# A change to a kernel

A Trainium2 kernel in raw Bass. Each change is traced through the code before it is run; then its result is given, and at the end why.

## The inputs

From the reference program:

~~~python
kernel_name = 'mk_prb_d1_jaxref_r4_2d5e0e'
~~~

The reference program's inputs, by name, type and shape:

~~~text
L0_attn_x: float32 [2, 2048, 512]
L0_attn_Wq: float32 [16, 32, 32]
L0_attn_Wdkv: float32 [16, 128, 32]
L0_attn_Wuk: float32 [16, 128, 32]
L0_attn_Wuv: float32 [16, 128, 32]
L0_attn_ln_g: float32 [16, 128]
L0_attn_ln_b: float32 [16, 128]
L0_attn_Wo_h: float32 [16, 32, 32]
L0_attn_Wo: float32 [512, 512]
L0_attn_bo: float32 [512]
L0_ffn_gate_w: float32 [512, 8]
L0_ffn_gate_b: float32 [8]
L0_ffn_expert_w: float32 [8, 512, 512]
L0_ffn_expert_b: float32 [8, 512]
~~~

## The kernel

This version passes the check below. Parts that the changes do not touch are left out, as marked.

~~~python
import numpy as np
import concourse.bass as bass
from concourse import mybir
from contextlib import ExitStack
def layer_kernel(nc, x, Wq, Wdkv, Wuk, Wuv, ln_g, ln_b, Wo_h, Wo, bo,
                 gate_w, gate_b, expert_w, expert_b, out):
    f32, f16, u32, i32 = mybir.dt.float32, mybir.dt.float16, mybir.dt.uint32, mybir.dt.int32
    ALU, ACT, AX = mybir.AluOpType, mybir.ActivationFunctionType, mybir.AxisListType.X
    ds = bass.ds
    B, S, E = x.shape
    H, L, HD = Wdkv.shape
    NE = gate_w.shape[1]
    P = 128
    KB = E // P
    HK = P // HD
    CH = 512
    CT = CH // P
    NC = S // CH
    ST = S // P
    BH = B * H
    V1 = HD + 1
    SCALE = 1.0 / float(L) ** 0.5
    WS = 256.0
    TOP = 2
    NT = B * ST
    HPB = P // HD
    PT = -(-(NT * TOP + NE - 1) // 2) * 2
    MS = 64.0
    AHEAD_G = 4
    LOWEST = -3.0e38
    FAR = 32768.0
    EPS = 1e-5
    q_dram = nc.dram_tensor("q_pieces", (2, BH * HD, S), f16, kind="Internal").ap()
    k_dram = nc.dram_tensor("k_pieces", (2, BH * HD, S), f16, kind="Internal").ap()
    v_dram = nc.dram_tensor("v_rows", (BH, P, ST, V1), f32, kind="Internal").ap()
    xn_dram = nc.dram_tensor("xn_rows", (NT * P, 2 * E), f16, kind="Internal").ap()
    id_dram = nc.dram_tensor("token_of_place", (P * PT, 1), u32, kind="Internal").ap()
    den_dram = nc.dram_tensor("denominators", (BH, 2, S), f32, kind="Internal").ap()
    inv_dram = nc.dram_tensor("inverses", (BH, S), f32, kind="Internal").ap()
    comb_dram = nc.dram_tensor("output_pieces", (P, 2 * KB * E), f16, kind="Internal").ap()
    y_dram = nc.dram_tensor("expert_rows", (PT * P, E), f32, kind="Internal").ap()
    ctx = ExitStack()
    with ctx:
        def sb(name, shape, dt):
            return ctx.enter_context(nc.sbuf_tensor(name, shape, dt))
        def sem(name):
            return ctx.enter_context(nc.semaphore(name))
# ... lines 48 to 76 left out
        def carve(arena):
            at = [0]
            def take(n, dt=f32):
                w = n if dt == f32 else n // 2
                a = arena[:, at[0]:at[0] + w]
                at[0] += w
                assert at[0] <= arena.shape[1], at[0]
                return a if dt == f32 else a.bitcast(dt)
            return take
# ... lines 86 to 127 left out
        idxf = sb("idxf", [P, CT, 8], f32)
        attnT = arena1[:, :].bitcast(f16).rearrange("p (g c z q) -> p g c z q", g=BH // HPB, c=NC, z=2)
        tB = carve(arena2)
        probs = [tB(2 * CH) for _ in range(4)]
        q_st = [tB(S, f16) for _ in range(2)]
        k_st = [tB(S, f16) for _ in range(2)]
        v_sb = [tB(ST * V1).rearrange("p (j f) -> p j f", j=ST) for _ in range(2)]
        ot = [tB(CH) for _ in range(2)]
        PMS = NC
        TR = 32
        pm = sb("pm", [P, NC, CT, PMS], f32)
        mx = sb("mx", [P, NC, CT], f32)
        mx16 = sb("mx16", [P, NC, TR], f16)
        mxT = sb("mxT", [P, NC, TR], f16)
        rest = comb_hl[:, :, :, :].rearrange("p a k e -> p (a k e)")
        sums_a, sums_b = ([rest.bitcast(f32)[:, (2 * half + w) * CH:(2 * half + w + 1) * CH] for w in range(2)] for half in range(2))
        inv = bv_bc[:, 0:CH]
        o_st = sb("o_st", [P, 2, CH], f16)
        den = sb("den", [P, 2, S // P], f32)
        rden = sb("rden", [P, S // P], f32)
        tR = carve(arena1)
        r_m16 = tR(NT * NE, f16)
        r_in, r_tot, r_incl, r_slot, r_tmp = (tR(NT * NE) for _ in range(5))
        r_n, r_tiles, r_cum, r_base = (tR(NE) for _ in range(4))
        r_int = tR(NT * TOP).bitcast(i32)
# ... lines 153 to 161 left out
        OUT_RING = 8
# ... lines 163 to 167 left out
        PS = ctx.enter_context(nc.psum_tensor("PS", [P, 8, CH], f32))
        OUT_SEMS = [f"{name}{q}" for name in ("xc_in", "out_done", "yg_in") for q in range(OUT_RING)]
# ... lines 170 to 182 left out
        def linker(engine, semaphore, base=0):
            n = [0]
            def link(ins):
                n[0] += 1
                ins.then_inc(semaphore, 1)
                engine.wait_ge(semaphore, count(base + n[0]))
            return link, n
        START = 4
        FROM_ZERO = ["id_zero", "id_done", "ids_in", "xg_in0", "xg_in1", "xg_in2", "xg_in3"] + OUT_SEMS[-OUT_RING:]
        def count(n):
            return n + START
        def start(engine, part):
            for semaphore in [s[name] for name in s if name not in FROM_ZERO][part::5]:
                engine.sem_inc(semaphore, START)
        def wait_stored(engine):
            for h in range(2):
                engine.wait_ge(s[f"q_out{h}"], count(16 * 2 * B * NC))
                engine.wait_ge(s[f"k_out{h}"], count(16 * 2 * B * NC))
                engine.wait_ge(s[f"x_out{h}"], count(16 * B * NC))
                engine.wait_ge(s[f"v_out{h}"], count(16 * NC))
# ... lines 203 to 215 left out
        PER_IT = B * CT
        def ahead_tile(i, p, o, more):
            q = p + o
            if q < 0 or (q >= PER_IT and not more):
                return None
            ii = i + q // PER_IT
            q %= PER_IT
            return ii * PER_IT + q, q // CT, q % CT, ii
        def run_tiles(engine, step):
            for p in range(-ROWS_AHEAD, 0):
                step(0, p, True)
            with engine.Fori(0, NC - 1) as i:
                for p in range(PER_IT):
                    step(i, p, True)
            for p in range(PER_IT):
                step(NC - 1, p, False)
        QUERIES_AHEAD, TURN_AHEAD, ROWS_AHEAD = 2, 3, 4
        def head_units():
            units = []
            for c in range(NC):
                d0 = CT * c
                if c == 0:
                    own = [(c, 0, (CH, CH), CH, True), (c, 2, (2 * P, P), 2 * P, True)]
                    units += own
                    continue
                full = [(c, j, (CH, CH), CH, False) for j in range(0, d0, 2)]
                diag = [(c, d0, (CH, CH - P), CH, True), (c, d0 + 2, (2 * P, P), 2 * P, True)]
                units += full[:-1] + diag + full[-1:]
            return units
        UNITS = head_units()
        NU = len(UNITS)
        LAST = {max(k for k, un in enumerate(UNITS) if un[0] == c): c for c in range(NC)}
        FIRST = {min(k for k, un in enumerate(UNITS) if un[0] == c): c for c in range(NC)}
        PIECES = [(i, p, min(CH, P * (i + 1) - CH * p)) for i in range(ST) for p in range(i // CT + 1)]
        NP_ = len(PIECES)
        PV_LAG, ROW_LAG = 2, 2
        S1_FROM = 8
        MOVE_LAG, DEN_LAG, ADD_LAG, REC_LAG, INV_LAG, BACK_LAG = (PV_LAG + d for d in (1, 3, 4, 6, 7, 9))
        MUL_LAG, HI_LAG, LO_LAG, KEEP_LAG = (PV_LAG + d for d in (12, 13, 14, 15))
        HEAD_END = NU - 1
        OT_OUT = 16 * 4 * NC // 2
        SPLIT = (13, 14, 15)
        LEAD = range(KEEP_LAG + 1)
        SPAN = range(KEEP_LAG + 1, 2 * NU + KEEP_LAG + 1)
        SPAN4 = range(KEEP_LAG + 1, HPB * NU + KEEP_LAG + 1)
        assert KEEP_LAG < NU
        DIAG = {k: d for d, k in enumerate(k for k, un in enumerate(UNITS) if un[4])}
        ND = len(DIAG)
        def parts(k):
            c, j, (wa, wb), off, _m = UNITS[k]
            return [(0, wa), (1, wb)] if off == CH else [(0, off + wb)]
        EXPS_TO = [sum(len(parts(q)) for q in range(k + 1)) for k in range(NU)]
        NX = EXPS_TO[-1]
        S2_RING, S1_RING = 3, 3
        assert NX % S2_RING == 0
        def exps(it, kk):
            u, k = divmod(kk, NU)
            return (it * 2 + u) * NX + EXPS_TO[k]
        def s2_bank(k, x):
            return 3 + (EXPS_TO[k] - len(parts(k)) + x) % S2_RING
        S1_BANK = [n % S1_RING for n in range(NP_ - 1)] + [1]
        S1_BACK = [min(d for d in range(1, NP_) if S1_BANK[n - d] == S1_BANK[n]) for n in range(NP_)]
        COLS = [0]
        for un in UNITS:
            COLS.append(COLS[-1] + sum(un[2]))
        BY_SLOT = [NP_ * cols // COLS[-1] for cols in COLS]
        EARLY = NP_ - BY_SLOT[S1_FROM]
        def slot_pieces(k):
            return [divmod(n + EARLY, NP_) for n in range(BY_SLOT[k], BY_SLOT[k + 1])]
        CHUNK_END = {max(n for n, pc in enumerate(PIECES) if pc[0] // CT == c): c for c in range(NC)}
        @block.sync
        def _(sp):
# ... lines 288 to 298 left out
            def step(i, p, more):
                at = ahead_tile(i, p, ROWS_AHEAD - 1, more)
                if at and at[2] == CT - 1 and more:
                    n, u, tl, ii = at
                    sp.wait_ge(s["xn_done"], count(n + 1))
                    sp.dma_start(x_in[u], x_v[u][:, ds((ii + 1) * CT, CT), :]).then_inc(s[f"x_in{u}"], 16)
                at = ahead_tile(i, p, 0, more)
                if at and at[2] % 2:
# ... lines 307 to 309 left out
                    for z, a in enumerate((k_hi, k_lo)):
                        sp.dma_start(k_v[z][u][:, :, ds(ii * CH + h * 2 * P, 2 * P)],
                                     a[:, :, h * 2 * P:(h + 1) * 2 * P]).then_inc(s[f"k_out{h}"], 16)
                    if tl == CT - 1:
                        sp.wait_ge(s["v_done"], count(n + 1))
                        sp.dma_start(v_v[u][:, :, ds(ii * (CT * V1), CT * V1)],
                                     v_st[u].rearrange("p h t f -> p h (t f)")).then_inc(s[f"v_out{u}"], 16)
                at = ahead_tile(i, p, ROWS_AHEAD, more)
                if at and at[2] % 2:
                    n, u, tl, ii = at
                    h = tl // 2
                    sp.wait_ge(s["xl_done"], count(n + 1))
                    sp.dma_start(xn_v[u][:, ds(ii * CT + h * 2, 2), :],
                                 x16[:, h * 2:h * 2 + 2].rearrange("p t z c -> p t (z c)")).then_inc(s[f"x_out{h}"], 16)
                at = ahead_tile(i, p, QUERIES_AHEAD, more)
                if at and at[2] % 2:
# ... lines 326 to 328 left out
                    for z, a in enumerate((q_hi, q_lo)):
                        sp.dma_start(q_v[z][u][:, :, ds(ii * CH + h * 2 * P, 2 * P)],
                                     a[:, :, h * 2 * P:(h + 1) * 2 * P]).then_inc(s[f"q_out{h}"], 16)
            run_tiles(sp, step)
            wait_stored(sp)
            def load_head(bh, u):
                for st, dram, order in ((q_st[u], q_dram, (0, 0, 1)), (k_st[u], k_dram, (0, 1, 0))):
                    for g, z in enumerate(order):
                        sp.dma_start(st[HD * g:HD * (g + 1), :], dram[z][ds(bh * HD, HD), :]).then_inc(s[f"ld{u}"], 16)
                sp.dma_start(v_sb[u], v_dram[ds(bh, 1), :, :, :].rearrange("o r j f -> (o r) j f")).then_inc(s[f"ld{u}"], 16)
            def max_row(sh, w, c):
                sp.wait_ge(s["mx_done"], count(sh * NC + c + 1))
                sp.sem_inc(s["row_at"], 1)
                for b in range(P // TR):
                    sp.dma_start(q_st[w][3 * HD:3 * HD + 1, c * CH:(c + 1) * CH].rearrange("o (r b i) -> o b r i", r=CT, i=TR)[:, b],
                                 mxT[TR * b:TR * b + CT, c, :]).then_inc(s[f"row_in{c}"], 16)
            def ot_moves(hd, u, c):
                o = ot[c % 2]
                sp.wait_ge(s["ot_done"], count(hd * NC + c + 1))
                sp.sem_inc(s["move_at"], 1)
                if c == 0:
                    sp.wait_ge(s["mul_done"], count(hd - 1))
                sp.sem_inc(s["move_at"], 1)
                r = slice(HD * c, HD * (c + 1))
                sp.dma_start(sums_a[u][r, :], o[0:HD, :]).then_inc(s[f"ot_out{c % 2}"], 16)
                sp.dma_start(sums_b[u][r, :], o[2 * HD:3 * HD, :]).then_inc(s[f"ot_out{c % 2}"], 16)
                for a in range(2):
                    sp.dma_start(den_dram[ds(hd, 1), a, c * CH:(c + 1) * CH],
                                 o[2 * HD * a + HD:2 * HD * a + V1, :]).then_inc(s[f"ot_out{c % 2}"], 16)
            def heads(j, more, span):
                for kk in span:
                    w, k = divmod(kk, NU)
                    hd, u = j * HPB + w, w % 2
                    if k == MOVE_LAG and w > 0 and (w < HPB - 1 or more):
                        sp.wait_ge(s["pv_done"], count(hd * NU))
                        sp.sem_inc(s["move_at"], 1)
                        load_head(hd + 1, 1 - u)
                    if k == MOVE_LAG + 1 and (w < HPB or more):
                        sp.wait_ge(s["stage_free"], count(hd))
                        sp.sem_inc(s["move_at"], 1)
                        sp.dma_start(stage, ew_v[:, ds(hd, 1), :].rearrange("p n o -> p (n o)")).then_inc(s["stage_in"], 16)
                    hk = kk - MOVE_LAG
                    if 0 <= hk and (hk < HPB * NU or more) and hk % NU in LAST:
                        ot_moves(j * HPB + hk // NU, hk // NU % 2, LAST[hk % NU])
                    hk = kk - ROW_LAG
                    if 0 <= hk and (hk < HPB * NU or more):
                        for ahead, n in slot_pieces(hk % NU):
                            if n in CHUNK_END and (hk // NU + ahead < HPB or more):
                                max_row(j * HPB + hk // NU + ahead, (hk // NU + ahead) % 2, CHUNK_END[n])
                    hk = kk - DEN_LAG
                    if 0 <= hk and hk % NU == HEAD_END:
                        hd = j * HPB + hk // NU
                        for par in range(2):
                            sp.wait_ge(s[f"ot_out{par}"], count((hd + 1) * OT_OUT))
                            sp.sem_inc(s["move_at"], 1)
                        sp.wait_ge(s["rden_done"], count(hd))
                        sp.sem_inc(s["move_at"], 1)
                        sp.dma_start(den[:], den_dram[ds(hd, 1)].rearrange("o a (p f) -> p (o a) f", p=P)).then_inc(s["den_in"], 16)
                    hk = kk - INV_LAG
                    if 0 <= hk and hk % NU == HEAD_END:
                        hd = j * HPB + hk // NU
                        sp.wait_ge(s["rden_done"], count(hd + 1))
                        sp.sem_inc(s["move_at"], 1)
                        sp.dma_start(inv_dram[ds(hd, 1)].rearrange("o (p f) -> (o p) f", p=P), rden[:]).then_inc(s["inv_out"], 16)
                    hk = kk - BACK_LAG
                    if 0 <= hk and hk % NU == HEAD_END:
                        hd = j * HPB + hk // NU
                        sp.wait_ge(s["inv_out"], count((hd + 1) * 16))
                        sp.sem_inc(s["move_at"], 1)
                        sp.wait_ge(s["o_lo_done"], count(hd))
                        sp.sem_inc(s["move_at"], 1)
                        for c in range(NC):
                            sp.dma_start(inv[HD * c:HD * (c + 1), :],
                                         inv_dram[ds(hd, 1), c * CH:(c + 1) * CH].to_broadcast([HD, CH])).then_inc(s["inv_in"], 16)
                    hk = kk - KEEP_LAG
                    if 0 <= hk and hk % NU == HEAD_END:
                        w, hd = hk // NU, j * HPB + hk // NU
                        sp.wait_ge(s["o_lo_done"], count(hd + 1))
                        sp.sem_inc(s["move_at"], 1)
                        for c in range(NC):
                            sp.dma_start(attnT[HD * w:HD * (w + 1), ds(j, 1), c].rearrange("p o z q -> p (o z) q"),
                                         o_st[HD * c:HD * (c + 1)]).then_inc(s["o_out"], 16)
            load_head(0, 0)
            load_head(1, 1)
            for c in range(NC - 1):
                max_row(0, 0, c)
            heads(0, True, LEAD)
            with sp.Fori(0, BH // HPB - 1) as j:
                heads(j, True, SPAN4)
            heads(BH // HPB - 1, False, SPAN4)
            def residual(m, q):
                sp.dma_start(xc[q], xc_v[q % B][ds(m * (OUT_RING // B) + q // B, 1)].rearrange("t p d -> (t p) d")
                             ).then_inc(s[f"xc_in{q}"], 16)
            def result(m, q):
                sp.wait_ge(s["acc_done"], count(m * OUT_RING + q + 1))
                sp.sem_inc(s["move_at"], 1)
                sp.dma_start(out_v[q % B][ds(m * (OUT_RING // B) + q // B, 1)].rearrange("t p d -> (t p) d"), acc[q]
                             ).then_inc(s[f"out_done{q}"], 16)
            sp.wait_ge(s["o_out"], count(16 * NC * BH))
            sp.dma_start(rest, comb_dram).then_inc(s["comb_in"], 16)
            for q in range(OUT_RING):
                residual(0, q)
            with sp.Fori(0, PT // 2) as i:
                for u in range(2):
                    sp.wait_ge(s["y_done"], count(i * 2 + u + 1))
                    sp.dma_start(y_dram[ds((i * 2 + u) * P, P), :], y_sb[u]).then_inc(s[f"y_st{u}"], 16)
            with sp.Fori(0, NT // OUT_RING - 1) as m:
                for q in range(OUT_RING):
# ... lines 437 to 443 left out
        def _(pool):
# ... lines 445 to 472 left out
            def step(i, p, more):
# ... lines 474 to 479 left out
                if at:
# ... lines 481 to 483 left out
                    g.tensor_tensor(xr[tl % 2].rearrange("p (h d) -> p h d", h=H), xn[:, tl, :].rearrange("p (h d) -> p h d", h=H),
                                    rs[tl % 2][:].unsqueeze(2).to_broadcast([P, H, HD]), ALU.mult).then_inc(s["xr_done"], 1)
            assert CT == KB
            run_tiles(pool, step)
# ... lines 488 to 490 left out
            def write_id(n):
                k, i = n % TOP, n // TOP
                g.indirect_dma_start(out=id_dram, out_offset=bass.IndirectOffsetOnAxis(ap=place_at[:, k, i:i + 1], axis=0),
                                     in_=token_id[:, i:i + 1], in_offset=None).then_inc(s["id_done"], 16)
            nought = g.to_reg(0.0)
            def mask(it, kk):
                c, j, _w, off, _m = UNITS[kk % NU]
                pool.wait_ge(s["exp_done"], count(exps(it, kk)))
                pool.sem_inc(s["mask_at"], 1)
                both = probs[kk % 4][:, 0:2 * off].rearrange("p (a s) -> p a s", a=2)
                wm, step = (2 * P, -P) if (c, j) == (0, 0) else (P, 0)
                g.affine_select(out=both[:, :, 0:wm], in_=both[:, :, 0:wm], compare_op=ALU.is_ge, fill=nought, base=0,
                                pattern=[[step, 2], [1, wm]], channel_multiplier=-1).then_inc(s["mask_done"], 1)
            def add_halves(hd, u):
                for par in range(2):
                    pool.wait_ge(s[f"ot_out{par}"], count((hd + 1) * OT_OUT))
                pool.sem_inc(s["sum_at"], 1)
                g.tensor_tensor(sums_a[u], sums_a[u], sums_b[u], ALU.add).then_inc(s["sum_done"], 1)
            def low_part(hd):
                pool.wait_ge(s["o_hi_done"], count(hd + 1))
                pool.sem_inc(s["lo_at"], 1)
                g.tensor_tensor(o_st[:, 1], inv, o_st[:, 0], ALU.subtract).then_inc(s["o_lo_done"], 1)
            def split(it, kk):
                u, k = divmod(kk, NU)
                n = it * 2 + u
                hi, lo = (w[:, ds(n, 1), :].rearrange("p n o -> p (n o)") for w in (w_hi_v, w_lo_v))
                if k == SPLIT[0]:
                    pool.wait_ge(s["stage_in"], count((n + 1) * 16))
                    g.tensor_tensor(hi, stage, ws_col[:].to_broadcast([P, E]), ALU.mult)
                if k == SPLIT[1]:
                    g.tensor_tensor(stage, stage, ws_col[:].to_broadcast([P, E]), ALU.mult).then_inc(s["scaled"], 1)
                if k == SPLIT[2]:
                    pool.wait_ge(s["scaled"], count(n + 1))
                    g.tensor_tensor(lo, stage, hi, ALU.subtract).then_inc(s["stage_free"], 1)
            def heads(it, more, span, ids_from):
                for n, kk in enumerate(span):
                    if (kk < 2 * NU or more) and kk % NU in SPLIT:
                        split(it, kk)
                    if (kk < 2 * NU or more) and kk % NU in DIAG:
                        mask(it, kk)
                    hk = kk - ADD_LAG
                    if 0 <= hk and hk % NU == HEAD_END:
                        add_halves(it * 2 + hk // NU, hk // NU)
                    hk = kk - LO_LAG
                    if 0 <= hk and hk % NU == HEAD_END:
                        low_part(it * 2 + hk // NU)
                    if ids_from is not None and ids_from + n < TOP * NT:
                        write_id(ids_from + n)
# ... lines 539 to 548 left out
            pool.wait_ge(s["ids_in"], 16)
            pool.wait_ge(s["stage_free"], count(BH))
            def gathers(i, first):
                for q in range(AHEAD_G):
                    n = i * AHEAD_G + q
                    if first and q == 1:
                        pool.wait_ge(s["pv_done"], count(NU * BH))
                    pool.wait_ge(s["gt_ps"], count(n - AHEAD_G + 1))
                    g.tensor_copy(cur_id[:, q:q + 1], ids[:, ds(n, 1)]).then_inc(s["cur_done"], 1)
                    pool.wait_ge(s["cur_done"], count(n + 1))
                    pool.sem_inc(s["gather_at"], 1)
                    g.indirect_dma_start(out=x_g[q], out_offset=None, in_=xn_dram,
                                         in_offset=bass.IndirectOffsetOnAxis(ap=cur_id[:, q:q + 1], axis=0)
                                         ).then_inc(s[f"xg_in{q}"], 16)
# ... lines 563 to 576 left out
        def _(act):
# ... lines 578 to 592 left out
            def spread(chunk, u):
                act.wait_ge(s["mv_done"], count(chunk + 1))
                a.activation(sd4[:], mv[:, u, :, 1], ACT.Sqrt, bias=eps[:]).then_inc(s["sd4_done"], 1)
# ... lines 596 to 644 left out
            act.wait_ge(s["comb_done"], count(KB))
            act.dma_start(comb_dram, rest).then_inc(s["comb_out"], 16)
            spread(0, 0)
            run_tiles(act, step)
            act.wait_ge(s["eb_in"], count(16))
            a.activation(eb_bc[:].rearrange("p e c -> p (e c)"), eb_bc[:].rearrange("p e c -> p (e c)"), ACT.Copy,
                         scale=1.0 / TOP).then_inc(s["eb_done"], 1)
            def heads(it, more, span):
                for kk in span:
                    hk = kk - HI_LAG
                    if 0 <= hk and hk % NU == HEAD_END:
                        hd = it * 2 + hk // NU
                        act.wait_ge(s["mul_done"], count(hd + 1))
                        act.wait_ge(s["o_out"], count(hd * (16 * NC)))
                        a.activation(o_st[:, 0], inv, ACT.Copy).then_inc(s["o_hi_done"], 1)
                    if kk < 2 * NU or more:
                        k = kk % NU
                        act.wait_ge(s["pv_done"], count(it * (2 * NU) + kk - 3))
                        for x, (a_, w) in enumerate(parts(k)):
                            act.wait_ge(s["s2_ps"], count(exps(it, kk) - len(parts(k)) + x + 1))
                            a.activation(probs[kk % 4][:, a_ * CH:a_ * CH + w], PS[:, s2_bank(k, x), 0:w], ACT.Exp,
                                         scale=SCALE).then_inc(s["exp_done"], 1)
                    pk = kk - PV_LAG
                    if 0 <= pk and (pk < 2 * NU or more) and pk % NU in LAST:
                        q = (pk // NU) * NC + LAST[pk % NU]
                        act.wait_ge(s["pv_done"], count(it * (2 * NU) + pk + 1))
                        act.wait_ge(s[f"ot_out{q % 2}"], count((it * NC + q // 2) * (16 * 4)))
                        a.activation(ot[q % 2][0:2 * HD + V1, :], PS[0:2 * HD + V1, 6 + q % 2, :], ACT.Copy).then_inc(s["ot_done"], 1)
            heads(0, True, LEAD)
            with act.Fori(0, BH // 2 - 1) as it:
                heads(it, True, SPAN)
            heads(BH // 2 - 1, False, SPAN)
            def turned(n, u):
                act.wait_ge(s["gt_ps"], count(n + 1))
                act.wait_ge(s["z_ps"], count(n - 1))
                a.activation(xg_T[u].rearrange("p z k c -> p (z k c)"),
                             PS[:, 4 + 2 * u:6 + 2 * u, :].rearrange("p z c -> p (z c)"), ACT.Copy).then_inc(s["gT_done"], 1)
# ... lines 682 to 685 left out
        def _(dve):
# ... lines 687 to 689 left out
            def means(u, ii, tiles):
                if 0 in tiles:
                    dve.wait_ge(s[f"x_in{u}"], count((ii + 1) * 16))
                for t in tiles:
                    v.bn_stats(stats[:, t, :], x_in[u][:, t, :])
                if CT - 1 not in tiles:
                    return
                v.drain()
                for t in range(CT):
                    last = v.bn_aggr(mv[:, u, t, :], stats[:, t, :])
                last.then_inc(s["mv_done"], 1)
            dve.wait_ge(s["g_in"], count(32))
            dve.wait_ge(s["w_in"], count(48))
            def per_head(t):
                return t.rearrange("p (h d) -> p h d", h=H)
# ... lines 705 to 741 left out
            v.scalar_tensor_tensor(out=bo_bc[:], in0=PS[:, 2, :], scalar=1.0 / TOP, in1=bo_bc[:],
                                   op0=ALU.mult, op1=ALU.add).then_inc(s["bob_done"], 1)
            for k in range(KB):
                dve.wait_ge(s["comb_hi"], count(k + 1))
                v.scalar_tensor_tensor(out=comb_hl[:, 1, k, :], in0=PS[:, 4 + k, :], scalar=WS, in1=comb_hl[:, 0, k, :],
                                       op0=ALU.mult, op1=ALU.subtract).then_inc(s["comb_done"], 1)
            dve.wait_ge(s["consts"], count(1))
            for u in range(2):
                last = v.memset(v_st[u][:, :, :, HD:V1], 1.0)
            link(last)
            def step(i, p, more):
# ... lines 753 to 758 left out
                if at:
                    n, u, tl, ii = at
                    dve.wait_ge(s["xr_done"], count(n - CT + 1))
                    v.tensor_scalar(xn[:, tl, :], x_in[u][:, tl, :], mv[:, u, tl, 0:1], rs4[:, u, tl:tl + 1],
                                    ALU.subtract, ALU.mult).then_inc(s["xn_done"], 1)
                at = ahead_tile(i, p, QUERIES_AHEAD, more)
                if at:
                    n, u, tl, ii = at
                    dve.wait_ge(s["y_ps"], count(n + 1))
                    dve.wait_ge(s["sd_done"], count(n - 1))
                    v.tensor_tensor(prod, PS[:, 0, :], xn[:, tl, :], ALU.mult).then_inc(s["prod_done"], 1)
                at = ahead_tile(i, p, QUERIES_AHEAD, more)
                if at:
# ... lines 772 to 775 left out
                    v.scalar_tensor_tensor(out=q_lo[:, :, tl * P:(tl + 1) * P], in0=PS[:, 1, :].rearrange("p (k c) -> p k c", k=KB),
                                           scalar=1.0 / WS, in1=q_hi[:, :, tl * P:(tl + 1) * P],
                                           op0=ALU.mult, op1=ALU.subtract).then_inc(s["ql_done"], 1)
                at = ahead_tile(i, p, 0, more)
                if at:
# ... lines 781 to 791 left out
                if at and at[2] == CT - 1:
                    lnk, cnt = linker(dve, s["dve_gates"], (ii * B + u) * 2)
                    dve.wait_ge(s["g_ps"], count(n + 1))
                    G = PS[:, 7, 0:CT * 2 * NE].rearrange("p (t z e) -> p t z e", t=CT, z=2)
                    lnk(v.scalar_tensor_tensor(out=lg[:], in0=G[:, :, 0, :], scalar=1.0 / WS,
                                               in1=gb_bc[:].unsqueeze(1).to_broadcast([P, CT, NE]), op0=ALU.mult, op1=ALU.add))
                    v.scalar_tensor_tensor(out=lg[:], in0=G[:, :, 1, :], scalar=1.0 / WS, in1=lg[:],
                                           op0=ALU.mult, op1=ALU.add).then_inc(s["lg_done"], 1)
                    v.drain()
                    for t in range(CT):
# ... lines 802 to 819 left out
            v.memset(r_exp, 0.0)
            v.tensor_tensor(r_m16.rearrange("p (g e) -> p g e", e=NE), chosen[:, 0], chosen[:, 1], ALU.add).then_inc(s["counted"], 1)
            dve.wait_ge(s["cnt_ps"], count(1))
            ge, eg = "p (g e) -> p g e", "p (e g) -> p e g"
# ... lines 824 to 842 left out
            for k in range(TOP):
                lnk(v.tensor_tensor(r_tmp.rearrange(ge, e=NE), chosen[:, k], r_slot.rearrange(ge, e=NE), ALU.mult))
                lnk(v.reduce_sum(r_f[:, k * NT:(k + 1) * NT], r_tmp.rearrange(ge, e=NE), AX))
            v.tensor_copy(place[:].rearrange("p k g -> p (k g)"), r_f)
# ... lines 847 to 851 left out
            v.scalar_tensor_tensor(out=place_at[:].rearrange("p k g -> p (k g)"), in0=r_tmp[:, 0:NT * TOP], scalar=float(PT),
                                   in1=r_f, op0=ALU.mult, op1=ALU.add)
            for e in range(NE):
                lnk(v.scalar_tensor_tensor(out=r_exp, in0=iota[:], scalar=r_cum[:, e:e + 1], in1=r_exp,
                                           op0=ALU.is_ge, op1=ALU.add))
            v.tensor_scalar(expert_of[:], r_exp, float(NE - 1), None, ALU.min).then_inc(s["placed"], 1)
            wait_stored(dve)
# ... lines 859 to 864 left out
            def piece(sh, n):
                i, p, w = PIECES[n]
                c, r = divmod(i, CT)
                dve.wait_ge(s["s1_ps"], count(sh * NP_ + n + 1))
                v.reduce_max(pm[:, c, r, p:p + 1], PS[:, S1_BANK[n], 0:w], AX).then_inc(s["s1_done"], 1)
                if n in CHUNK_END:
                    lnk, cnt = linker(dve, s["dveM"], (sh * NC + c) * 2)
                    dve.wait_ge(s["s1_done"], count(sh * NP_ + n + 1))
                    lnk(v.reduce_max(mx[:, c, :], pm[:, c, :, :], AX))
                    lnk(v.tensor_scalar(mx16[:, c, 0:CT], mx[:, c, :], 1.0 / MS, None, ALU.mult))
                    dve.wait_ge(s[f"row_in{c}"], count(sh * 16 * (P // TR)))
                    v.transpose(mxT[:, c, :], mx16[:, c, :]).then_inc(s["mx_done"], 1)
            def invert(hd):
                lnk, cnt = linker(dve, s["dveN"], hd)
                dve.wait_ge(s["den_in"], count((hd + 1) * 16))
                dve.wait_ge(s["inv_out"], count(hd * 16))
                lnk(v.tensor_tensor(den[:, 0], den[:, 0], den[:, 1], ALU.add))
                v.reciprocal(rden[:], den[:, 0]).then_inc(s["rden_done"], 1)
            def scale(hd, u):
                dve.wait_ge(s["inv_in"], count((hd + 1) * (16 * NC)))
                dve.wait_ge(s["sum_done"], count(hd + 1))
                v.tensor_tensor(inv, inv, sums_a[u], ALU.mult).then_inc(s["mul_done"], 1)
            def heads(it, more, span):
                for kk in span:
                    if kk < 2 * NU or more:
                        u, k = divmod(kk, NU)
                        for ahead, n in slot_pieces(k):
                            if u + ahead < 2 or more:
                                piece(it * 2 + u + ahead, n)
                    hk = kk - REC_LAG
                    if 0 <= hk and hk % NU == HEAD_END:
                        invert(it * 2 + hk // NU)
                    hk = kk - MUL_LAG
                    if 0 <= hk and hk % NU == HEAD_END:
                        scale(it * 2 + hk // NU, hk // NU)
            for n in range(EARLY):
                piece(0, n)
            heads(0, True, LEAD)
            with dve.Fori(0, BH // 2 - 1) as it:
                heads(it, True, SPAN)
            heads(BH // 2 - 1, False, SPAN)
            dve.wait_ge(s["eb_done"], count(1))
            with dve.Fori(0, PT // 2) as i:
                for u in range(2):
                    n = i * 2 + u
                    e = dve.value_load(expert_of[0:1, ds(n, 1)], min_val=0, max_val=NE - 1)
                    dve.wait_ge(s["z_ps"], count(n + 1))
                    dve.wait_ge(s[f"y_st{u}"], count(i * 16))
                    v.scalar_tensor_tensor(out=y_sb[u], in0=PS[:, u, :], scalar=1.0 / (WS * TOP),
                                           in1=eb_bc[:, ds(e, 1), :].rearrange("p e c -> p (e c)"),
                                           op0=ALU.mult, op1=ALU.add).then_inc(s["half_done"], 1)
                    dve.wait_ge(s["half_done"], count(n + 1))
                    v.scalar_tensor_tensor(out=y_sb[u], in0=y_sb[u], scalar=0.0, in1=bo_bc[:],
                                           op0=ALU.max, op1=ALU.add).then_inc(s["y_done"], 1)
            def sums(m, q):
                n = m * OUT_RING + q
                lnk, cnt = linker(dve, s["dveE"], n * 2)
                dve.wait_ge(s[f"out_done{q}"], count(m * 16))
                dve.wait_ge(s[f"xc_in{q}"], count((m + 1) * 16))
                dve.wait_ge(s["proj_ps"], count(n + 1))
                lnk(v.scalar_tensor_tensor(out=acc[q], in0=PS[:, q, :], scalar=1.0 / WS, in1=xc[q], op0=ALU.mult, op1=ALU.add))
                dve.wait_ge(s[f"yg_in{q}"], (m + 1) * (16 * TOP))
                lnk(v.tensor_tensor(acc[q], acc[q], y_g[q][0], ALU.add))
                v.tensor_tensor(acc[q], acc[q], y_g[q][1], ALU.add).then_inc(s["acc_done"], 1)
            with dve.Fori(0, NT // OUT_RING) as m:
                for q in range(OUT_RING):
                    sums(m, q)
        @block.tensor
        def _(pe):
# ... lines 934 to 967 left out
            def step(i, p, more):
# ... lines 969 to 1013 left out
                if at:
                    n, u, tl, ii = at
                    pe.wait_ge(s["kl_done"], count(n))
                    R_ = P - P // KB + 2
# ... lines 1018 to 1032 left out
            def halves(bank, cols, lhsT, rhs, start, stop):
                for h in range(0, P, P // 2):
                    last = t.matmul(PS[h:h + P // 2, bank, cols], lhsT[:, h:h + P // 2], rhs, start=start, stop=stop)
                return last
            def piece(sh, w, n, first):
                i, p, wd = PIECES[n]
                if not (first and n < S1_RING):
                    pe.wait_ge(s["s1_done"], count(sh * NP_ + n + 1 - S1_BACK[n]))
                diag = p == i // CT
                last = halves(S1_BANK[n], slice(0, wd), q_st[w][0:3 * HD, i * P:(i + 1) * P], k_st[w][0:3 * HD, p * CH:p * CH + wd],
                              True, not diag)
                if diag:
                    last = halves(S1_BANK[n], slice(wd - P, wd), deny[:], later[:], False, True)
                last.then_inc(s["s1_ps"], 1)
            def heads(it, more, span):
                for kk in span:
                    u, k = divmod(kk, NU)
                    beside = []
                    if kk < 2 * NU or more:
                        c, j, wds, off, _m = UNITS[k]
                        if k in FIRST:
                            pe.wait_ge(s[f"row_in{c}"], count((it * 2 + u + 1) * 16 * (P // TR)))
                        beside = [(ahead, n) for ahead, n in slot_pieces(k) if u + ahead < 2 or more]
                        if k == S1_FROM and beside:
                            pe.wait_ge(s[f"ld{(u + 1) % 2}"], count((it + 1 + (u + 1) // 2) * LOADS))
                        lone = len(parts(k)) == 1
                        for a in range(2):
                            x = 0 if lone else a
                            if a == x:
                                pe.wait_ge(s["exp_done"], count(exps(it, kk) - len(parts(k)) + x + 1 - S2_RING))
                            at = a * off if lone else 0
                            last = halves(s2_bank(k, x), slice(at, at + wds[a]), k_st[u % 2][0:3 * HD + 1, (j + a) * P:(j + a + 1) * P],
                                          q_st[u % 2][0:3 * HD + 1, (c + 1) * CH - wds[a]:(c + 1) * CH], True, True)
                            if a == 1 or not lone:
                                last.then_inc(s["s2_ps"], 1)
                            if a == 0 and beside:
                                ahead, n = beside[0]
                                piece(it * 2 + u + ahead, (u + ahead) % 2, n, False)
                    pk = kk - PV_LAG
                    if 0 <= pk and (pk < 2 * NU or more):
                        pu, p_ = divmod(pk, NU)
                        c, j, wds, off, _m = UNITS[p_]
                        if p_ in DIAG:
                            pe.wait_ge(s["mask_done"], count((it * 2 + pu) * ND + DIAG[p_] + 1))
                        else:
                            pe.wait_ge(s["exp_done"], count(exps(it, pk)))
                        if p_ in FIRST:
                            pe.wait_ge(s["ot_done"], count(it * (2 * NC) + pu * NC + c - 1))
                        for a in range(2):
                            rows_ = slice(2 * HD * a, 2 * HD * a + V1)
                            last = t.matmul(PS[rows_, 6 + c % 2, CH - wds[a]:CH], v_sb[pu % 2][:, j + a, :],
                                            probs[pk % 4][:, a * off:a * off + wds[a]],
                                            start=p_ in FIRST, stop=p_ in LAST)
                        last.then_inc(s["pv_done"], 1)
                    for ahead, n in beside[1:]:
                        piece(it * 2 + u + ahead, (u + ahead) % 2, n, False)
            LOADS = 7 * 16
# ... lines 1090 to 1095 left out
            heads(BH // 2 - 1, False, SPAN)
            pe.wait_ge(s["ot_done"], count(NC * BH))
            def turn(n, i, q):
                u = q % 2
                pe.wait_ge(s[f"xg_in{q}"], (i + 1) * 16)
                pe.wait_ge(s["gT_done"], count(n - 1))
                for z in range(2):
                    for k in range(KB):
                        last = t.matmul(PS[:, 4 + 2 * u + z, k * P:(k + 1) * P], x_g[q][:, z * E + k * P:z * E + (k + 1) * P],
                                        ident16[:], start=True, stop=True)
                last.then_inc(s["gt_ps"], 1)
            pairs = ((0, 0), (1, 0), (0, 1))
            pe.wait_ge(s["stage_free"], count(BH))
            def experts(i, more):
                for q in range(AHEAD_G):
                    n, u = i * AHEAD_G + q, q % 2
                    if q < AHEAD_G - 1 or more:
                        turn(n + 1, i + (q + 1) // AHEAD_G, (q + 1) % AHEAD_G)
                    e = pe.value_load(expert_of[0:1, ds(n, 1)], min_val=0, max_val=NE - 1)
                    pe.wait_ge(s["gT_done"], count(n + 1))
                    pe.wait_ge(s["half_done"], count(n - 1))
                    terms = [(k, z, y) for k in range(KB) for z, y in pairs]
                    for q_, (k, z, y) in enumerate(terms):
                        w = (w_hi, w_lo)[y]
                        last = t.matmul(PS[:, u, :], xg_T[u][:, z, k, :],
                                        w[:, ds(e, 1), k * E:(k + 1) * E].rearrange("p e c -> p (e c)"),
                                        start=q_ == 0, stop=q_ == len(terms) - 1)
                    last.then_inc(s["z_ps"], 1)
            turn(0, 0, 0)
            with pe.Fori(0, PT // AHEAD_G - 1) as i:
                experts(i, True)
            experts(PT // AHEAD_G - 1, False)
            pe.wait_ge(s["gT_done"], count(PT))
            pe.wait_ge(s["half_done"], count(PT))
            pe.wait_ge(s["o_out"], count(16 * NC * BH))
            pe.wait_ge(s["comb_in"], count(16))
            def project(m, q, again):
                u, at = q % B, q // B * P
                if again:
                    pe.wait_ge(s["dveE"], count((m * OUT_RING + q - OUT_RING) * 2 + 1))
                terms = [(k, z, y) for k in range(KB) for z, y in pairs]
                for q_, (k, z, y) in enumerate(terms):
                    last = t.matmul(PS[:, q, :], attnT[:, u * KB + k, ds(m, 1), z, at:at + P].rearrange("p o q -> p (o q)"),
                                    comb_hl[:, y, k, :], start=q_ == 0, stop=q_ == len(terms) - 1)
                last.then_inc(s["proj_ps"], 1)
# ... lines 1141 to 1145 left out
_INS = ["x", "Wq", "Wdkv", "Wuk", "Wuv", "ln_g", "ln_b", "Wo_h", "Wo", "bo", "gate_w", "gate_b", "expert_w", "expert_b"]
def kernel(L0_attn_x, L0_attn_Wq, L0_attn_Wdkv, L0_attn_Wuk, L0_attn_Wuv, L0_attn_ln_g, L0_attn_ln_b, L0_attn_Wo_h,
# ... lines 1148 to 1156 left out
    for name, value in zip(_INS, given):
        a = _np.ascontiguousarray(value)
        arrays[f"in_{name}"] = a
        args.append(nc.dram_tensor(f"in_{name}", a.shape, _mybir.dt.from_np(a.dtype), kind="ExternalInput").ap())
    out = nc.dram_tensor("out_0", tuple(L0_attn_x.shape), _mybir.dt.float32, kind="ExternalOutput").ap()
# ... lines 1162 to 1165 left out
~~~

## The check

Each version is built for the chip and then run in the instruction-level simulator with its race detector on. The run must end, and the outputs must be finite and agree with the reference within bounds. A version can fail by a data race, a semaphore race, a deadlock, NaN or inf, wrong values, a read of memory that it has not written, or a refusal by the build. The simulator fills memory that was never written with NaN and refuses most reads of bytes that still belong to an earlier tile.

## Change 1, to the kernel above

~~~diff
--- before.py
+++ after.py
@@ -140,7 +140,7 @@
         mx16 = sb("mx16", [P, NC, TR], f16)
         mxT = sb("mxT", [P, NC, TR], f16)
         rest = comb_hl[:, :, :, :].rearrange("p a k e -> p (a k e)")
-        sums_a, sums_b = ([rest.bitcast(f32)[:, (2 * half + w) * CH:(2 * half + w + 1) * CH] for w in range(2)] for half in range(2))
+        sums = [rest.bitcast(f32)[:, 2 * w * CH:2 * (w + 1) * CH].rearrange("p (a q) -> p a q", a=2) for w in range(2)]
         inv = bv_bc[:, 0:CH]
         o_st = sb("o_st", [P, 2, CH], f16)
         den = sb("den", [P, 2, S // P], f32)
@@ -250,10 +250,10 @@
         NP_ = len(PIECES)
         PV_LAG, ROW_LAG = 2, 2
         S1_FROM = 8
-        MOVE_LAG, DEN_LAG, ADD_LAG, REC_LAG, INV_LAG, BACK_LAG = (PV_LAG + d for d in (1, 3, 4, 6, 7, 9))
-        MUL_LAG, HI_LAG, LO_LAG, KEEP_LAG = (PV_LAG + d for d in (12, 13, 14, 15))
+        MOVE_LAG, DEN_LAG, ADD_LAG, REC_LAG, INV_LAG, BACK_LAG = (PV_LAG + d for d in (1, 3, 5, 6, 7, 9))
+        MUL_LAG, HI_LAG, LO_LAG, KEEP_LAG = (PV_LAG + d for d in (12, 14, 15, 17))
         HEAD_END = NU - 1
-        OT_OUT = 16 * 4 * NC // 2
+        OT_OUT = 16 * 2 * NC // 2
         SPLIT = (13, 14, 15)
         LEAD = range(KEEP_LAG + 1)
         SPAN = range(KEEP_LAG + 1, 2 * NU + KEEP_LAG + 1)
@@ -339,9 +339,8 @@
             def max_row(sh, w, c):
                 sp.wait_ge(s["mx_done"], count(sh * NC + c + 1))
                 sp.sem_inc(s["row_at"], 1)
-                for b in range(P // TR):
-                    sp.dma_start(q_st[w][3 * HD:3 * HD + 1, c * CH:(c + 1) * CH].rearrange("o (r b i) -> o b r i", r=CT, i=TR)[:, b],
-                                 mxT[TR * b:TR * b + CT, c, :]).then_inc(s[f"row_in{c}"], 16)
+                sp.dma_start(q_st[w][3 * HD:3 * HD + 1, c * CH:(c + 1) * CH].rearrange("o (r b i) -> o b r i", r=CT, i=TR),
+                             mxT[:, c, :].rearrange("(b t) i -> b t i", t=TR)[:, 0:CT]).then_inc(s[f"row_in{c}"], 16)
             def ot_moves(hd, u, c):
                 o = ot[c % 2]
                 sp.wait_ge(s["ot_done"], count(hd * NC + c + 1))
@@ -349,12 +348,11 @@
                 if c == 0:
                     sp.wait_ge(s["mul_done"], count(hd - 1))
                 sp.sem_inc(s["move_at"], 1)
-                r = slice(HD * c, HD * (c + 1))
-                sp.dma_start(sums_a[u][r, :], o[0:HD, :]).then_inc(s[f"ot_out{c % 2}"], 16)
-                sp.dma_start(sums_b[u][r, :], o[2 * HD:3 * HD, :]).then_inc(s[f"ot_out{c % 2}"], 16)
-                for a in range(2):
-                    sp.dma_start(den_dram[ds(hd, 1), a, c * CH:(c + 1) * CH],
-                                 o[2 * HD * a + HD:2 * HD * a + V1, :]).then_inc(s[f"ot_out{c % 2}"], 16)
+                rows = o.rearrange("(a r) q -> a r q", a=2)
+                sp.dma_start(sums[u][HD * c:HD * (c + 1)].rearrange("r a q -> a r q"), rows[:, 0:HD]
+                             ).then_inc(s[f"ot_out{c % 2}"], 16)
+                sp.dma_start(den_dram[ds(hd, 1), :, c * CH:(c + 1) * CH].rearrange("o a q -> a o q"), rows[:, HD:V1]
+                             ).then_inc(s[f"ot_out{c % 2}"], 16)
             def heads(j, more, span):
                 for kk in span:
                     w, k = divmod(kk, NU)
@@ -397,17 +395,16 @@
                         sp.sem_inc(s["move_at"], 1)
                         sp.wait_ge(s["o_lo_done"], count(hd))
                         sp.sem_inc(s["move_at"], 1)
-                        for c in range(NC):
-                            sp.dma_start(inv[HD * c:HD * (c + 1), :],
-                                         inv_dram[ds(hd, 1), c * CH:(c + 1) * CH].to_broadcast([HD, CH])).then_inc(s["inv_in"], 16)
+                        sp.dma_start(inv.rearrange("(c d) q -> c d q", c=NC),
+                                     inv_dram[ds(hd, 1)].rearrange("o (c q) -> c o q", c=NC).to_broadcast([NC, HD, CH])
+                                     ).then_inc(s["inv_in"], 16)
                     hk = kk - KEEP_LAG
                     if 0 <= hk and hk % NU == HEAD_END:
                         w, hd = hk // NU, j * HPB + hk // NU
                         sp.wait_ge(s["o_lo_done"], count(hd + 1))
                         sp.sem_inc(s["move_at"], 1)
-                        for c in range(NC):
-                            sp.dma_start(attnT[HD * w:HD * (w + 1), ds(j, 1), c].rearrange("p o z q -> p (o z) q"),
-                                         o_st[HD * c:HD * (c + 1)]).then_inc(s["o_out"], 16)
+                        sp.dma_start(attnT[HD * w:HD * (w + 1), ds(j, 1)].rearrange("p o c z q -> c (p o) (z q)"),
+                                     o_st[:, :, :].rearrange("(c d) z q -> c d (z q)", c=NC)).then_inc(s["o_out"], 16)
             load_head(0, 0)
             load_head(1, 1)
             for c in range(NC - 1):
@@ -424,7 +421,7 @@
                 sp.sem_inc(s["move_at"], 1)
                 sp.dma_start(out_v[q % B][ds(m * (OUT_RING // B) + q // B, 1)].rearrange("t p d -> (t p) d"), acc[q]
                              ).then_inc(s[f"out_done{q}"], 16)
-            sp.wait_ge(s["o_out"], count(16 * NC * BH))
+            sp.wait_ge(s["o_out"], count(16 * BH))
             sp.dma_start(rest, comb_dram).then_inc(s["comb_in"], 16)
             for q in range(OUT_RING):
                 residual(0, q)
@@ -505,7 +502,7 @@
                 for par in range(2):
                     pool.wait_ge(s[f"ot_out{par}"], count((hd + 1) * OT_OUT))
                 pool.sem_inc(s["sum_at"], 1)
-                g.tensor_tensor(sums_a[u], sums_a[u], sums_b[u], ALU.add).then_inc(s["sum_done"], 1)
+                g.tensor_tensor(sums[u][:, 0], sums[u][:, 0], sums[u][:, 1], ALU.add).then_inc(s["sum_done"], 1)
             def low_part(hd):
                 pool.wait_ge(s["o_hi_done"], count(hd + 1))
                 pool.sem_inc(s["lo_at"], 1)
@@ -655,7 +652,7 @@
                     if 0 <= hk and hk % NU == HEAD_END:
                         hd = it * 2 + hk // NU
                         act.wait_ge(s["mul_done"], count(hd + 1))
-                        act.wait_ge(s["o_out"], count(hd * (16 * NC)))
+                        act.wait_ge(s["o_out"], count(hd * 16))
                         a.activation(o_st[:, 0], inv, ACT.Copy).then_inc(s["o_hi_done"], 1)
                     if kk < 2 * NU or more:
                         k = kk % NU
@@ -668,7 +665,7 @@
                     if 0 <= pk and (pk < 2 * NU or more) and pk % NU in LAST:
                         q = (pk // NU) * NC + LAST[pk % NU]
                         act.wait_ge(s["pv_done"], count(it * (2 * NU) + pk + 1))
-                        act.wait_ge(s[f"ot_out{q % 2}"], count((it * NC + q // 2) * (16 * 4)))
+                        act.wait_ge(s[f"ot_out{q % 2}"], count((it * NC + q // 2) * (16 * 2)))
                         a.activation(ot[q % 2][0:2 * HD + V1, :], PS[0:2 * HD + V1, 6 + q % 2, :], ACT.Copy).then_inc(s["ot_done"], 1)
             heads(0, True, LEAD)
             with act.Fori(0, BH // 2 - 1) as it:
@@ -872,7 +869,7 @@
                     dve.wait_ge(s["s1_done"], count(sh * NP_ + n + 1))
                     lnk(v.reduce_max(mx[:, c, :], pm[:, c, :, :], AX))
                     lnk(v.tensor_scalar(mx16[:, c, 0:CT], mx[:, c, :], 1.0 / MS, None, ALU.mult))
-                    dve.wait_ge(s[f"row_in{c}"], count(sh * 16 * (P // TR)))
+                    dve.wait_ge(s[f"row_in{c}"], count(sh * 16))
                     v.transpose(mxT[:, c, :], mx16[:, c, :]).then_inc(s["mx_done"], 1)
             def invert(hd):
                 lnk, cnt = linker(dve, s["dveN"], hd)
@@ -881,9 +878,9 @@
                 lnk(v.tensor_tensor(den[:, 0], den[:, 0], den[:, 1], ALU.add))
                 v.reciprocal(rden[:], den[:, 0]).then_inc(s["rden_done"], 1)
             def scale(hd, u):
-                dve.wait_ge(s["inv_in"], count((hd + 1) * (16 * NC)))
+                dve.wait_ge(s["inv_in"], count((hd + 1) * 16))
                 dve.wait_ge(s["sum_done"], count(hd + 1))
-                v.tensor_tensor(inv, inv, sums_a[u], ALU.mult).then_inc(s["mul_done"], 1)
+                v.tensor_tensor(inv, inv, sums[u][:, 0], ALU.mult).then_inc(s["mul_done"], 1)
             def heads(it, more, span):
                 for kk in span:
                     if kk < 2 * NU or more:
@@ -1051,7 +1048,7 @@
                     if kk < 2 * NU or more:
                         c, j, wds, off, _m = UNITS[k]
                         if k in FIRST:
-                            pe.wait_ge(s[f"row_in{c}"], count((it * 2 + u + 1) * 16 * (P // TR)))
+                            pe.wait_ge(s[f"row_in{c}"], count((it * 2 + u + 1) * 16))
                         beside = [(ahead, n) for ahead, n in slot_pieces(k) if u + ahead < 2 or more]
                         if k == S1_FROM and beside:
                             pe.wait_ge(s[f"ld{(u + 1) % 2}"], count((it + 1 + (u + 1) // 2) * LOADS))
@@ -1127,7 +1124,7 @@
             experts(PT // AHEAD_G - 1, False)
             pe.wait_ge(s["gT_done"], count(PT))
             pe.wait_ge(s["half_done"], count(PT))
-            pe.wait_ge(s["o_out"], count(16 * NC * BH))
+            pe.wait_ge(s["o_out"], count(16 * BH))
             pe.wait_ge(s["comb_in"], count(16))
             def project(m, q, again):
                 u, at = q % B, q // B * P
~~~

### Trace

1. The hunks, in order.
 - `sums_a, sums_b` become `sums[w]`, a `[P, 2, CH]` view of `rest`.
 - `ADD_LAG` rises by 1, `HI_LAG` by 1, `LO_LAG` by 1 and `KEEP_LAG` by 2. `OT_OUT` uses 2 DMAs in place of 4.
 - `max_row`: four DMAs become one, from `mxT` to row 3*HD of `q_st`, on `row_in{c}`.
 - `ot_moves`: four DMAs become two, from `ot` to `sums` and `den_dram`, on `ot_out{0,1}`.
 - Back-load of `inv`: NC DMAs become one (`inv_in`).
 - Keep: NC DMAs from `o_st` to `attnT` become one (`o_out`).
 - SP's final `o_out` wait becomes `count(16 * BH)`.
 - `add_halves` and `scale` take `sums[u][:, 0]` and `[:, 1]`.
 - ACT's `o_out` and `ot_out` waits, DVE's `row_in` and `inv_in` waits, and PE's `row_in` and final `o_out` waits are rescaled.

2. Sizes. `rows = o.rearrange("(a r) q -> a r q", a=2)` gives r = 64, and the second half starts at 2*HD. That fits HD = 32, so HPB = 4. `inv.rearrange("(c d) q -> c d q", c=NC)` matched to HD rows needs NC = 4, hence S = 2048, CT = 4, ST = 16. E = 512 follows from `assert CT == KB`. UNITS holds 2 + 4 + 6 + 8 = 20, so NU = 20 and HEAD_END = 19.

3. Does `assert KEEP_LAG < NU` still hold? KEEP_LAG = 2 + 17 = 19, and 19 < 20. LEAD is 0..19, SPAN is 20..59, SPAN4 is 20..99. The keep slots are kk = 38 and 58 in a pair, and 38, 58, 78, 98 in a group of four, so all lie inside. The first keep needs kk = 38, outside LEAD, so none is emitted twice. The other tail slots for head 0 are DEN 24, ADD 26, REC 27, INV 28, BACK 30, MUL 33, HI 35, LO 36. A loop trip covers kk = 40..59 as the next trip's first 20 units, and these meet the start of the next SPAN at local 20. No unit is skipped or repeated.

4. The pool's `heads` takes `ids_from + n`, and LEAD is now 20 long where it was 18. The callers are in the omitted lines, so that count is not decided here; SPAN keeps length 40.

5. `row_in{c}`. One DMA per head adds 16. DVE before head sh's transpose waits `count(sh * 16)`: head 0 needs 0, head 1 needs 16, head 7 needs 112, which means all earlier reads of `mxT[:, c]` are complete. PE waits `(it * 2 + u + 1) * 16`; head 0 needs 16, head 7 needs 128. The counts match, and only one DMA is in flight per c, so no partial fill can satisfy a wait.

6. `ot_out{par}`. Each chunk issues two DMAs, 32. A head has two chunks per parity, 64, and `OT_OUT = 16 * 2 * 4 // 2 = 64`. ACT for q waits `(it * NC + q // 2) * 32`. At it = 0, q = 0 needs 0, q = 2 needs 32 and q = 7 needs 96 (chunks 1, 3, 5 on parity 1). At it = 1, q = 0 needs 128, four previous chunks. All match. ACT refills `ot[c % 2]` only after both moves finish, and SP's next move on that parity follows `ot_done`, so the two pairs never mix increments.

7. `inv_in` and `o_out`. `scale` waits `(hd + 1) * 16`, for one load. ACT waits `hd * 16` before overwriting `o_st[:, 0]`, which is every earlier keep. The pool's write of `o_st[:, 1]` follows `o_hi_done`, hence that wait too. The final waits are `16 * BH` for BH keeps. No old multiplier of NC remains in a printed line.

8. Could the longer lags form a cycle? For head 0, LO is at slot 36 and SP's keep at 38. Head 1's BACK at slot 50 waits `o_lo_done` ≥ 1, supplied at 36. Head 1's HI at 55 waits the keep issued at 38. ADD at 26 waits moves that SP issues at slot 22. MUL at 33 waits that sum and the back-load from 30. Every dependence points to an earlier slot, and `ot_moves` at c = 0 asks for `mul_done` of head hd-2 only. No cycle shows.

9. Space and aliasing of `sums`. `rest` is 2*4*512 f16, or 2048 f32, which is 4 * CH. `sums[0]` takes 0..1023 and `sums[1]` takes 1024..2047, disjoint. Who writes `[:, 0]` and `[:, 1]` before the pool's add? The sums DMA for c = 0..3 fills partitions 32c..32c+31 in both halves, and both `ot_out` waits cover them. In `scale`, DVE's wait for `sum_done` stands before the line that names `sums[u][:, 0]`. The next writer, head hd+2, waits for `mul_done`. The later restore of `rest` follows the last keep. Both inputs of the add and of the multiply start at partition 0.

10. Shapes. sums DMA: destination (2, 32, 512), source `rows[:, 0:32]` (2, 32, 512). den: (2, 1, 512) on both sides, reading partitions 32 and 96; ACT wrote rows 0..96, so nothing unwritten is read. row: destination (1, 4, 4, 32) against source (4, 4, 32), equal after the unit dim; source partitions 32b + r go to column r*128 + b*32, the same mapping as the former loop. inv: (4, 32, 512), the DRAM side broadcasting over d. keep: source (4, 32, 1024), destination c, (p o), (z q) is (4, 32, 1024), with z at step CH so (z q) merges. Taken as written, each byte of the den, row, inv and keep DMAs goes where the old DMAs put it, and those of the sums DMA go to the halves of `sums[u]` that the pool now adds.

11. Are those SBUF patterns legal? `mxT` has dims b (32 partitions) and t (1 partition); `inv` and `o_st` have c (32 partitions) and d (1 partition); `sums` and `attnT` lead with a free step and put partitions second. The Trainium skill page "DMA: Bandwidth & Descriptors" states that an SBUF-side pattern whose non-leading dim steps whole partitions builds and runs, but the DGE on silicon applies that step inside the row, except for a destination walked through a shape register. It adds that neuron-cc refuses the plain transposed form. On silicon this is a real danger: `d` would walk along a row of `inv`. Whether the simulator in this check follows the silicon or the flat index, the Trainium skill does not say. This stays open as the main risk, with wrong values or NaN as its result and a refusal as a lesser one.

12. `"p o c z q -> c (p o) (z q)"` merges p with an inner unit dim o. The printed passing lines merge a unit dim only on the outer side. A strict merge check might object; a unit dim normally merges freely. Small risk.

13. Weighing. The counts, lags, aliasing and shapes all close. The riskiest new access is the multi-dim partition walk of step 11. Under the pattern's flat meaning, step 10's shape and address match closes it, and the skill page says such a DMA builds and runs. The forecast is a pass in the simulator, with considerable doubt from that addressing warning; the next candidate is wrong values.

Verdict before the run: it passes the check (chance of passing: 60 in 100).

### Result

The version was refused by the build.

~~~text
AssertionError: Cannot rearrange SBTensorHandle or PSumTensorHandle across different partitions
  line 1159, in kernel: layer_kernel(nc, *args, out)
  line 286, in layer_kernel: @block.sync
  line 411, in _: max_row(0, 0, c)
  line 343, in max_row: mxT[:, c, :].rearrange("(b t) i -> b t i", t=TR)[:, 0:CT]).then_inc(s[f"row_in{c}"], 16)
~~~

## Why change 1 failed

Another version passed the same check. Against the failing version (the hunks that bear on the fault; 3 others are left out):

~~~diff
--- before.py
+++ after.py
@@ -253,7 +253,7 @@
         MOVE_LAG, DEN_LAG, ADD_LAG, REC_LAG, INV_LAG, BACK_LAG = (PV_LAG + d for d in (1, 3, 5, 6, 7, 9))
         MUL_LAG, HI_LAG, LO_LAG, KEEP_LAG = (PV_LAG + d for d in (12, 14, 15, 17))
         HEAD_END = NU - 1
-        OT_OUT = 16 * 2 * NC // 2
+        OT_OUT = 16 * 3 * NC // 2
         SPLIT = (13, 14, 15)
         LEAD = range(KEEP_LAG + 1)
         SPAN = range(KEEP_LAG + 1, 2 * NU + KEEP_LAG + 1)
@@ -339,8 +339,9 @@
             def max_row(sh, w, c):
                 sp.wait_ge(s["mx_done"], count(sh * NC + c + 1))
                 sp.sem_inc(s["row_at"], 1)
-                sp.dma_start(q_st[w][3 * HD:3 * HD + 1, c * CH:(c + 1) * CH].rearrange("o (r b i) -> o b r i", r=CT, i=TR),
-                             mxT[:, c, :].rearrange("(b t) i -> b t i", t=TR)[:, 0:CT]).then_inc(s[f"row_in{c}"], 16)
+                for b in range(P // TR):
+                    sp.dma_start(q_st[w][3 * HD:3 * HD + 1, c * CH:(c + 1) * CH].rearrange("o (r b i) -> o b r i", r=CT, i=TR)[:, b],
+                                 mxT[TR * b:TR * b + CT, c, :]).then_inc(s[f"row_in{c}"], 16)
             def ot_moves(hd, u, c):
                 o = ot[c % 2]
                 sp.wait_ge(s["ot_done"], count(hd * NC + c + 1))
@@ -348,10 +349,9 @@
                 if c == 0:
                     sp.wait_ge(s["mul_done"], count(hd - 1))
                 sp.sem_inc(s["move_at"], 1)
-                rows = o.rearrange("(a r) q -> a r q", a=2)
-                sp.dma_start(sums[u][HD * c:HD * (c + 1)].rearrange("r a q -> a r q"), rows[:, 0:HD]
-                             ).then_inc(s[f"ot_out{c % 2}"], 16)
-                sp.dma_start(den_dram[ds(hd, 1), :, c * CH:(c + 1) * CH].rearrange("o a q -> a o q"), rows[:, HD:V1]
+                for a in range(2):
+                    sp.dma_start(pair[u][c:P:NC, a], o[2 * HD * a:2 * HD * a + HD, :]).then_inc(s[f"ot_out{c % 2}"], 16)
+                sp.dma_start(den_dram[ds(hd, 1), :, c * CH:(c + 1) * CH].rearrange("o a q -> (o a) q"), o[HD:2 * HD + V1:2 * HD, :]
                              ).then_inc(s[f"ot_out{c % 2}"], 16)
             def heads(j, more, span):
                 for kk in span:
@@ -395,16 +395,15 @@
                         sp.sem_inc(s["move_at"], 1)
                         sp.wait_ge(s["o_lo_done"], count(hd))
                         sp.sem_inc(s["move_at"], 1)
-                        sp.dma_start(inv.rearrange("(c d) q -> c d q", c=NC),
-                                     inv_dram[ds(hd, 1)].rearrange("o (c q) -> c o q", c=NC).to_broadcast([NC, HD, CH])
+                        sp.dma_start(inv, inv_dram[ds(hd, 1)].to_broadcast([HD, S])
                                      ).then_inc(s["inv_in"], 16)
                     hk = kk - KEEP_LAG
                     if 0 <= hk and hk % NU == HEAD_END:
                         w, hd = hk // NU, j * HPB + hk // NU
                         sp.wait_ge(s["o_lo_done"], count(hd + 1))
                         sp.sem_inc(s["move_at"], 1)
-                        sp.dma_start(attnT[HD * w:HD * (w + 1), ds(j, 1)].rearrange("p o c z q -> c (p o) (z q)"),
-                                     o_st[:, :, :].rearrange("(c d) z q -> c d (z q)", c=NC)).then_inc(s["o_out"], 16)
+                        sp.dma_start(attnT[HD * w:HD * (w + 1), ds(j, 1)].rearrange("p o c z q -> p (o c z q)"),
+                                     o_st[:, :, :].rearrange("p z q -> p (z q)")).then_inc(s["o_out"], 16)
             load_head(0, 0)
             load_head(1, 1)
             for c in range(NC - 1):
@@ -665,7 +664,7 @@
                     if 0 <= pk and (pk < 2 * NU or more) and pk % NU in LAST:
                         q = (pk // NU) * NC + LAST[pk % NU]
                         act.wait_ge(s["pv_done"], count(it * (2 * NU) + pk + 1))
-                        act.wait_ge(s[f"ot_out{q % 2}"], count((it * NC + q // 2) * (16 * 2)))
+                        act.wait_ge(s[f"ot_out{q % 2}"], count((it * NC + q // 2) * (16 * 3)))
                         a.activation(ot[q % 2][0:2 * HD + V1, :], PS[0:2 * HD + V1, 6 + q % 2, :], ACT.Copy).then_inc(s["ot_done"], 1)
             heads(0, True, LEAD)
             with act.Fori(0, BH // 2 - 1) as it:
@@ -869,7 +868,7 @@
                     dve.wait_ge(s["s1_done"], count(sh * NP_ + n + 1))
                     lnk(v.reduce_max(mx[:, c, :], pm[:, c, :, :], AX))
                     lnk(v.tensor_scalar(mx16[:, c, 0:CT], mx[:, c, :], 1.0 / MS, None, ALU.mult))
-                    dve.wait_ge(s[f"row_in{c}"], count(sh * 16))
+                    dve.wait_ge(s[f"row_in{c}"], count(sh * 16 * (P // TR)))
                     v.transpose(mxT[:, c, :], mx16[:, c, :]).then_inc(s["mx_done"], 1)
             def invert(hd):
                 lnk, cnt = linker(dve, s["dveN"], hd)
@@ -1048,7 +1047,7 @@
                     if kk < 2 * NU or more:
                         c, j, wds, off, _m = UNITS[k]
                         if k in FIRST:
-                            pe.wait_ge(s[f"row_in{c}"], count((it * 2 + u + 1) * 16))
+                            pe.wait_ge(s[f"row_in{c}"], count((it * 2 + u + 1) * 16 * (P // TR)))
                         beside = [(ahead, n) for ahead, n in slot_pieces(k) if u + ahead < 2 or more]
                         if k == S1_FROM and beside:
                             pe.wait_ge(s[f"ld{(u + 1) % 2}"], count((it + 1 + (u + 1) // 2) * LOADS))
~~~

`max_row` builds its DMA source with `mxT[:, c, :].rearrange("(b t) i -> b t i", t=TR)[:, 0:CT]`. In `mxT`, allocated as `[P, NC, TR]`, dim 0 is the partition dim of an SBUF tensor. The pattern splits P = 128 into b = 4 blocks of 32 partitions and t = 32 single partitions.

The builder's rule, which comes from the message, forbids a `rearrange` of an SBUF or PSUM handle across partitions. Tracing the SP block gets past the two `load_head` calls and stops at the first `max_row(0, 0, c)`, before any semaphore matters.

The repair restores the loop over b with plain slices `mxT[TR * b:TR * b + CT, c, :]`, together with the factor `P // TR` in the `row_in` waits.

It also drops `o.rearrange("(a r) q -> a r q", a=2)`, `inv.rearrange("(c d) q -> c d q", c=NC)` and the `o_st` split. These would likely meet the same refusal (not run).

In their place come slices such as `pair[u][c:P:NC, a]`, which put chunk c on partitions d*NC + c. `inv` then loads through `to_broadcast([HD, S])`, and the keep pairs `p (o c z q)` with `p (z q)`. `OT_OUT` and ACT's `ot_out` wait move to 3 DMAs per chunk. This is a cure: no SBUF partition dim is split or moved any more.

On a chip. The build refuses this version, so no program exists and nothing reaches a chip.

The trace in hindsight. Step 11 reached the right lines: it listed `mxT` with dims b and t, and `inv` and `o_st` with c and d. It left out `rows = o.rearrange("(a r) q -> a r q", a=2)`, which splits the partitions of `ot` in the same way. It then ranked a refusal "a lesser one". Step 13 relied on the words "builds and runs" in the Trainium skill's DMA page, though that page tells what becomes of such a view once it exists (its example is `(k p) f -> p k f`), not whether this builder's `rearrange` will make one. The message disagrees with the assumption that it would.

Step 10 compared shapes and addresses and never asked whether the view could be constructed.

The printed code gave a hint: `max_row` and the old keep looped over slices, and every printed `rearrange` of an SBUF tile left the partition dim (`p`, or `o` for the one row of `q_st`) alone in front, while splits such as `(p f)` stood only on DRAM tensors. Step 12 spent its doubt on a unit-dim merge and passed over the partition split. The counts in steps 3, 5, 6 and 7 hold on a recount.

To carry over. When a change folds a loop of partition-sliced DMAs into one DMA, check for each SBUF operand whether its `rearrange` splits, merges or moves dim 0, because this builder refuses such a split. Matching shapes and semaphore counts do not answer that question.
